# A change to a kernel

A Trainium2 kernel in Tile. Each change is traced through the code before it is run; then its result is given, and at the end why.

## The inputs

From the reference program:

~~~python
kernel_name = 'mk_gnn_preln_d1_gnn_r8_08bc4e'
_drawn_inputs = setup_inputs
def setup_inputs(seed: int=0):
    np.random.seed(seed)
    _w = jnp.asarray
    def _rec_inputs():
        import jax
        import jax.numpy as jnp
        _gk = jax.random.key(seed)
        x = -0.0003713 + 1 * jax.random.normal(jax.random.fold_in(_gk, 1), (12500, 128), jnp.float32)
        _s = jax.random.randint(jax.random.fold_in(_gk, 2), (200000,), 0, 12500, jnp.int32)
        _d = jax.random.randint(jax.random.fold_in(_gk, 3), (200000,), 0, 12500, jnp.int32)
        _loop = jnp.arange(12500, dtype=jnp.int32)
        src = jnp.concatenate([_s, _d, _loop])
        dst = jnp.concatenate([_d, _s, _loop])
        _o = jnp.argsort(dst, stable=True)
        src = src[_o]
        dst = dst[_o]
        edge_attr_48 = -4.21973e-05 + 0.999841 * jax.random.normal(jax.random.fold_in(_gk, 12), (412500, 48), jnp.float32)
        return (x, src, dst, edge_attr_48)
    x, src, dst, edge_attr_48 = _rec_inputs()
    def _L0_gnn_setup():
        import jax, jax.numpy as jnp
        import numpy as np
        N_NODES = 12500
        N_EDGES = 200000
        NODE_DIM = 128
        EDGE_DIM = 48
        GLOBAL_DIM = 64
        N_GRAPHS = 64
        HIDDEN = 256
        key = jax.random.key(seed)
        ks = jax.random.split(key, 9)
        nodes = jax.random.normal(ks[0], (N_NODES, NODE_DIM), dtype=jnp.float32)
        edges = jax.random.normal(ks[1], (N_EDGES, EDGE_DIM), dtype=jnp.float32)
        edge_index = jax.random.randint(ks[2], (2, N_EDGES), 0, N_NODES, dtype=jnp.int64)
        batch = jnp.sort(jax.random.randint(ks[3], (N_NODES,), 0, N_GRAPHS, dtype=jnp.int64))
        graph_globals = jax.random.normal(ks[4], (N_GRAPHS, GLOBAL_DIM), dtype=jnp.float32)
        in_dim = NODE_DIM + EDGE_DIM + GLOBAL_DIM
        s1 = 1.0 / np.sqrt(in_dim)
        s2 = 1.0 / np.sqrt(HIDDEN)
        W1 = jax.random.uniform(ks[5], (in_dim, HIDDEN), minval=-s1, maxval=s1, dtype=jnp.float32)
        b1 = jax.random.uniform(ks[6], (HIDDEN,), minval=-s1, maxval=s1, dtype=jnp.float32)
        W2 = jax.random.uniform(ks[7], (HIDDEN, NODE_DIM), minval=-s2, maxval=s2, dtype=jnp.float32)
        b2 = jax.random.uniform(ks[8], (NODE_DIM,), minval=-s2, maxval=s2, dtype=jnp.float32)
        return {'nodes': nodes, 'edges': edges, 'edge_index': edge_index, 'batch': batch, 'graph_globals': graph_globals, 'W1': W1, 'b1': b1, 'W2': W2, 'b2': b2}
    _L0_gnn_all = _L0_gnn_setup()
    _L0_gnn_in = {k: v for k, v in _L0_gnn_all.items() if k in ('graph_globals', 'W1', 'b1', 'W2', 'b2')}
    del _L0_gnn_all
    return {'x': x, 'src': src, 'dst': dst, 'edge_attr_48': edge_attr_48, 'L0_gnn_graph_globals': _L0_gnn_in['graph_globals'], 'L0_gnn_W1': _L0_gnn_in['W1'], 'L0_gnn_b1': _L0_gnn_in['b1'], 'L0_gnn_W2': _L0_gnn_in['W2'], 'L0_gnn_b2': _L0_gnn_in['b2']}
def setup_inputs(seed=0):
    import zlib
    import numpy as np
    out = dict(_drawn_inputs(seed))
    spreads = {}
    factors = {'L0_gnn_b1': 4.149}
    for name, (base, spread) in spreads.items():
        noise = np.random.default_rng([zlib.crc32(name.encode()), seed]).standard_normal(out[name].shape)
        drawn = base * np.exp(spread * noise) if base else spread * noise
        out[name] = jnp.asarray(drawn.astype(out[name].dtype))
    for name, factor in factors.items():
        out[name] = (out[name] * factor).astype(out[name].dtype)
    return out
~~~

## The kernel

This version passes the check below.

~~~python
from contextlib import ExitStack
import concourse.bass as bass
import concourse.tile as tile
from concourse import mybir
from concourse.bass import ds
from concourse._compat import with_exitstack
F32 = mybir.dt.float32
I32 = mybir.dt.int32
AF = mybir.ActivationFunctionType
OP = mybir.AluOpType
AX = mybir.AxisListType
DVE = mybir.EngineType.DVE
PSUM = bass.MemoryType.PSUM
P = 128
EPS = 1e-5
@with_exitstack
def kernel_body(
    ctx: ExitStack,
    tc: tile.TileContext,
    x: bass.AP,
    dst: bass.AP,
    edge_attr: bass.AP,
    graph_globals: bass.AP,
    W1: bass.AP,
    b1: bass.AP,
    W2: bass.AP,
    b2: bass.AP,
    out: bass.AP,
):
    nc = tc.nc
    N, D = x.shape
    E, DE = edge_attr.shape
    G = graph_globals.shape[1]
    H = W1.shape[1]
    NH = H // P
    HI = 64
    K2 = HI + DE
    T = 6
    CE = P * T
    CG = 3
    GE = CG * CE
    W = 32
    BEFORE, STEP = 40, 24
    WG = STEP * (CG - 1) + W
    NCH = E // CE
    NGF = NCH // CG
    TAIL = E - NCH * CE
    assert NCH % CG == 0 and TAIL % T == 0 and 0 < TAIL
    TP = TAIL // T
    NG = NGF + 1
    PER = 11
    SPAN = GE * N * PER // E
    EACH = -(-SPAN // PER)
    NGP = -(-NG // PER) * PER
    HALF = GE * N // (2 * E)
    SLACK = 47
    def centre(g):
        return SPAN * (g // PER) + EACH * (g % PER) + HALF
    def low(g):
        return max(0, min(N - 1, centre(g) - SLACK))
    def high(g):
        return max(0, min(N - 1, centre(g) + SLACK))
    blocks = []
    n0 = 0
    if N % (4 * P):
        assert N % (4 * P) % 2 == 0 and N % (4 * P) <= 2 * P
        blocks.append((0, N % (4 * P) // 2, 2))
        n0 = N % (4 * P)
    while n0 < N:
        r = 4 if N - n0 > 4 * P else 2
        blocks.append((n0, P, r))
        n0 += r * P
    NBL = len(blocks)
    NS = NG // 2
    assert NG % 2 == 0
    ready = [max(g for g in range(NG) if low(g) - BEFORE < a + m * r) // 2 for a, m, r in blocks]
    parts = [(0, 30)]
    while parts[-1][0] + parts[-1][1] < NCH:
        c0 = parts[-1][0] + parts[-1][1]
        parts.append((c0, min(126, NCH - c0)))
    const = ctx.enter_context(tc.tile_pool(name="const", bufs=1))
    rel = const.tile([P, NCH, T], F32)
    relt = const.tile([P, T], F32)
    aggT = const.tile([DE, N + BEFORE + HI], F32)
    at_i = const.tile([1, NGP], I32)
    bad = const.tile([1, 1], I32)
    ident = const.tile([P, P], F32)
    iota = const.tile([P, HI], F32)
    ones = const.tile([P, 1], F32)
    eps = const.tile([P, 1], F32)
    over = const.tile([P, 1], F32)
    w1h = const.tile([D, H], F32)
    w1a = const.tile([P, H], F32)
    w1u = const.tile([G, H], F32)
    w2 = const.tile([P, NH, D], F32)
    b1_sb = const.tile([P, NH], F32)
    u = const.tile([G, 1], F32)
    b2_sb = const.tile([P, D], F32)
    bias = const.tile([P, NH], F32)
    def load_edges(e, c0, n):
        nc.sync.dma_start(
            e[:, :n], edge_attr[c0 * CE:(c0 + n) * CE].rearrange("(c p t) d -> p c (t d)", p=P, t=T))
    def load_tail(e):
        nc.sync.dma_start(e[:TP, 0], edge_attr[NCH * CE:E].rearrange("(p t) d -> p (t d)", t=T))
    def rows_of(ap, a, m, r):
        return ap[a:a + m * r].rearrange("(p r) d -> p (r d)", r=r)
    def by_rows(m):
        k = m - m % 16
        return [(0, k)] + ([(k, m)] if k < m else [])
    fast = ExitStack()
    with fast:
        ep = fast.enter_context(tc.tile_pool(name="edges", bufs=14))
        ohp = fast.enter_context(tc.tile_pool(name="oh", bufs=4))
        dp = fast.enter_context(tc.tile_pool(name="dst", bufs=2))
        xp = fast.enter_context(tc.tile_pool(name="x", bufs=4))
        mp = fast.enter_context(tc.tile_pool(name="mlp", bufs=2))
        ps_agg = fast.enter_context(tc.tile_pool(name="ps_agg", bufs=1, space=PSUM))
        ps_t = fast.enter_context(tc.tile_pool(name="ps_t", bufs=1, space=PSUM))
        ps_h = fast.enter_context(tc.tile_pool(name="ps_h", bufs=2, space=PSUM))
        ps_o = fast.enter_context(tc.tile_pool(name="ps_o", bufs=1, space=PSUM))
        one = fast.enter_context(tc.tile_pool(name="once", bufs=1))
        NACC = 4
        acc = [ps_agg.tile([P, 512], F32, name=f"ps{i}") for i in range(NACC)]
        NCK = 2 * len(parts) + 2
        chk = one.tile([P, NCK + 1], F32)
        offrow = one.tile([1, 126], F32)
        off = one.tile([126, 1], F32)
        mids = one.tile([1, NGP], I32)
        cen = one.tile([1, NGP], F32)
        dev = one.tile([1, NGP], F32)
        devc = one.tile([1, NGP], F32)
        edges, onehots, xs, scale, shift, xbs, ht, hids, pos, outs = ({} for _ in range(10))
        banks, dsts, reps = {}, {}, {}
        def load_dst(i):
            c0, rows = parts[i]
            di = dp.tile([126, CE], I32, name="di")
            md = dp.tile([126, 1], I32, name="md")
            with nc.allow_non_contiguous_dma(reason="one number a row"):
                nc.sync.dma_start(
                    md[:rows],
                    dst[c0 * CE:(c0 + rows) * CE].rearrange("(g e) -> g e", e=GE)[:, GE // 2:GE // 2 + 1]
                    .to_broadcast([rows // CG, CG]))
            nc.sync.dma_start(di[:rows], dst[c0 * CE:(c0 + rows) * CE].rearrange("(c e) -> c e", e=CE))
            dsts[i] = di, md
        def shift_dst(i):
            c0, rows = parts[i]
            di, md = dsts[i]
            sub = dp.tile([126, 1], F32, name="sub")
            nc.vector.tensor_tensor(sub[:rows], md[:rows], off[:rows], OP.add)
            df = dp.tile([126, CE], F32, name="df")
            nc.vector.tensor_scalar(df[:rows], di[:rows], sub[:rows], None, OP.subtract)
            dsts[i] = df
        def spread_dst(i, h):
            c0, rows = parts[i]
            dv = dsts[i].rearrange("c (p t) -> c t p", t=T)
            pt = ps_t.tile([P, 512], F32, name="pt")
            for t in range(3):
                nc.tensor.transpose(pt[:, t * rows:(t + 1) * rows], dv[:rows, 3 * h + t, :], ident[:rows, :rows])
            nc.scalar.copy(
                rel[:, c0:c0 + rows, 3 * h:3 * h + 3].rearrange("p c t -> p t c"),
                pt[:, :3 * rows].rearrange("p (t c) -> p t c", t=3))
        def outside(v, n, m, col):
            sc = mp.tile([P, CE], F32, name="sc")
            nc.scalar.activation(sc[:n, :m], v, AF.Relu, scale=-1.0, accum_out=chk[:n, col:col + 1])
            nc.scalar.activation(sc[:n, :m], v, AF.Relu, bias=over[:n], accum_out=chk[:n, col + 1:col + 2])
        def check_dst(i):
            rows = parts[i][1]
            outside(dsts[i][:rows], rows, CE, 2 * i)
        def load(g):
            e = ep.tile([P, CG, T * DE], F32, name="e")
            if g < NGF:
                load_edges(e, g * CG, CG)
            else:
                load_tail(e)
            edges[g] = e
        def onehot(s):
            oh = ohp.tile([P, 2, CG * T, W], F32, name="oh")
            n = 2 * CG if 2 * s + 1 < NGF else CG
            def compare(to, k, m, r):
                nc.vector.tensor_tensor(
                    to, iota[:k, None, :W].to_broadcast([k, m, W]), r[:, :, None].to_broadcast([k, m, W]), OP.is_equal)
            compare(oh.rearrange("p g n w -> p (g n) w")[:, :n * T], P, n * T,
                    rel[:, 2 * s * CG:2 * s * CG + n, :].rearrange("p c t -> p (c t)"))
            if n == CG:
                compare(oh[:TP, 1, :T], TP, T, relt[:TP])
            onehots[s] = oh
        def aggregate(s):
            es, oh, ps = (edges.pop(2 * s), edges.pop(2 * s + 1)), onehots.pop(s), acc[s % NACC]
            for i in range(CG * T):
                c, t = i // T, i % T
                for h in range(2):
                    if 2 * s + h < NGF:
                        k, at, last = P, STEP * c, CG * T
                    else:
                        k, at, last = TP, STEP, T
                    if i < last:
                        nc.tensor.matmul(
                            ps[HI * h:HI * h + DE, at:at + W], es[h][:k, c, t * DE:(t + 1) * DE], oh[:k, h, i, :],
                            start=(i == 0), stop=(i == last - 1), skip_group_check=True)
        def add(s):
            for h in range(2):
                g = 2 * s + h
                _, v = nc.values_load_multi_w_load_instructions(
                    at_i[0:1, g:g + 1], engines=[DVE], min_val=low(g), max_val=high(g),
                    skip_runtime_bounds_check_because="clamped to these on the chip")
                a, w = (0, WG) if g < NGF else (STEP, W)
                to = aggT[:DE, ds(v[0] + a, w)]
                nc.vector.tensor_tensor(to, to, acc[s % NACC][HI * h:HI * h + DE, a:a + w], OP.add)
        def load_x(j):
            a, m, r = blocks[j]
            xt = xp.tile([P, 4, D], F32, name="xt")
            xv = xt.rearrange("p r d -> p (r d)")[:, :r * D]
            for p0, p1 in by_rows(m):
                nc.sync.dma_start(xv[p0:p1], rows_of(x, a + p0 * r, p1 - p0, r))
            xs[j] = xt
        def stats(j):
            a, m, r = blocks[j]
            st = mp.tile([P, 4, 6], F32, name="st")
            mv = mp.tile([P, 4, 2], F32, name="mv")
            for q in range(r):
                nc.vector.bn_stats(st[:m, q, :], xs[j][:m, q, :])
            for q in range(r):
                nc.vector.bn_aggr(mv[:m, q, :], st[:m, q, :])
            scale[j] = st, mv
        def root(j):
            a, m, r = blocks[j]
            st, mv = scale[j]
            sc = mp.tile([P, 4], F32, name="sc4")
            nc.scalar.activation(sc[:m, :r], mv[:m, :r, 1], AF.Sqrt, bias=eps[:m])
            scale[j] = sc, mv
        def factors(j):
            a, m, r = blocks[j]
            sc, mv = scale[j]
            sh = mp.tile([P, 4], F32, name="sh4")
            nc.vector.reciprocal(sc[:m, :r], sc[:m, :r])
            nc.vector.scalar_tensor_tensor(sh[:m, :r], mv[:m, :r, 0], -1.0, sc[:m, :r], OP.mult, OP.mult)
            scale[j], shift[j] = sc, sh
        def plus_b2(j):
            a, m, r = blocks[j]
            xb = mp.tile([P, 4, D], F32, name="xb", bufs=4)
            nc.gpsimd.tensor_tensor(xb[:m, :r], xs[j][:m, :r], b2_sb[:m, None, :].to_broadcast([m, r, D]), OP.add)
            xbs[j] = xb
        def normal(j):
            a, m, r = blocks[j]
            xn = mp.tile([P, 4, D], F32, name="xn")
            for q in range(r):
                nc.scalar.activation(xn[:m, q], xs[j][:m, q], AF.Relu,
                                     bias=shift[j][:m, q:q + 1], scale=scale[j][:m, q:q + 1])
            ht[j] = xn
        def turn(j):
            a, m, r = blocks[j]
            pt = ps_t.tile([P, 512], F32, name="pt")
            for q in range(r):
                nc.tensor.transpose(pt[:, q * m:(q + 1) * m], ht[j][:m, q], ident[:m, :m])
            ht[j] = pt
        def keep(j):
            a, m, r = blocks[j]
            hT = mp.tile([P, 4 * P], F32, name="hT")
            nc.scalar.copy(hT[:, :m * r].rearrange("d (p r) -> d r p", r=r),
                           ht[j][:, :m * r].rearrange("d (r p) -> d r p", r=r))
            ht[j] = hT
        def bank(j, h):
            n = blocks[j][1] * blocks[j][2]
            small = n <= 256
            if h == 0 or not small:
                banks[j] = ps_h.tile([P, 512], F32, name="ph")
            return n, small, banks[j][:, 256 * h * small:256 * h * small + n]
        def first_h(j):
            for h in range(NH):
                n, small, ph = bank(j, h)
                nc.tensor.matmul(ph, w1h[:, h * P:(h + 1) * P], ht[j][:, :n], start=(h == 0 or not small),
                                 stop=False, skip_group_check=True)
                hids[j, h] = ph
        def repeat(j):
            a, m, r = blocks[j]
            rp = mp.tile([P, 4 * P], F32, name="rp")
            nc.scalar.copy(rp[HI:K2, :m * r], aggT[:DE, BEFORE + a:BEFORE + a + m * r])
            reps[j] = rp
        def first_a(j):
            a, m, r = blocks[j]
            n = m * r
            two = j in reps
            for q in range(0, n, 256):
                w = min(256, n - q)
                for h in range(NH):
                    if h and two:
                        nc.tensor.matmul(hids[j, h][:, q:q + w], w1a[HI:K2, h * P:(h + 1) * P], reps[j][HI:K2, q:q + w],
                                         start=False, stop=True, skip_group_check=True)
                    else:
                        c = BEFORE + a + q
                        nc.tensor.matmul(hids[j, h][:, q:q + w], w1a[:DE, h * P:(h + 1) * P], aggT[:DE, c:c + w],
                                         start=False, stop=True, skip_group_check=True)
        def relu(j):
            a, m, r = blocks[j]
            hids[j] = mp.tile([P, NH, 4, P], F32, name="hid")
            for h in range(NH):
                nc.scalar.activation(hids[j][:, h, :r, :m], hids.pop((j, h)).rearrange("h (p r) -> h r p", r=r),
                                     AF.Relu, bias=bias[:, h:h + 1])
        def second(j):
            a, m, r = blocks[j]
            pos[j] = ps_o.tile([P, 4, D], F32, name="po")
            for q in range(r):
                for h in range(NH):
                    nc.tensor.matmul(pos[j][:m, q], hids[j][:, h, q, :m], w2[:, h], start=(h == 0), stop=(h == NH - 1))
        def result(j):
            a, m, r = blocks[j]
            ot = mp.tile([P, 4, D], F32, name="ot", bufs=3)
            nc.vector.tensor_tensor(ot[:m, :r], pos[j][:m, :r], xbs[j][:m, :r], OP.add)
            outs[j] = ot
        def store(j):
            a, m, r = blocks[j]
            ov = outs[j].rearrange("p r d -> p (r d)")[:, :r * D]
            for p0, p1 in by_rows(m):
                nc.sync.dma_start(rows_of(out, a + p0 * r, p1 - p0, r), ov[p0:p1])
        def load_weights():
            nc.gpsimd.dma_start(w1h, W1[0:D])
            nc.gpsimd.dma_start(w1a[0:DE], W1[D:D + DE])
            nc.gpsimd.dma_start(w1a[HI:K2], W1[D:D + DE])
            nc.gpsimd.dma_start(w1u, W1[D + DE:D + DE + G])
            with nc.allow_non_contiguous_dma(reason="a few hundred numbers, once"):
                nc.gpsimd.dma_start(b1_sb, b1.rearrange("(a p) -> p a", p=P))
                nc.gpsimd.dma_start(u, graph_globals[0:1].rearrange("a g -> g a"))
            nc.gpsimd.dma_start(w2, W2.rearrange("(a p) d -> p a d", p=P))
            nc.gpsimd.dma_start(b2_sb, b2[None, :].to_broadcast([P, D]))
        def bias_of_globals():
            pb = ps_o.tile([P, 4, D], F32, name="po")
            pv = pb.rearrange("p r d -> p (r d)")
            for h in range(NH):
                nc.tensor.matmul(pv[:, h:h + 1], w1u[:, h * P:(h + 1) * P], u, start=True, stop=True)
            nc.vector.tensor_tensor(bias, pv[:, :NH], b1_sb, OP.add)
        def places():
            mf = one.tile([1, NGP], F32)
            nc.vector.tensor_copy(mf, mids)
            nc.vector.tensor_tensor(dev, mf, cen, OP.subtract)
            nc.vector.tensor_scalar(devc, dev, float(-SLACK), float(SLACK), OP.max, OP.min)
            nc.vector.tensor_tensor(mf, devc, cen, OP.add)
            nc.vector.tensor_scalar(at_i, mf, 0.0, float(N - 1), OP.max, OP.min)
        def deviation():
            nc.vector.tensor_tensor(dev, dev, devc, OP.subtract)
            nc.vector.tensor_tensor(devc, dev, dev, OP.mult)
            nc.vector.tensor_reduce(chk[0:1, NCK:NCK + 1], devc[:, :NG], AX.X, OP.max)
        def tail_dst():
            di = one.tile([P, T], I32)
            md = one.tile([P, 1], I32)
            ta = NCH * CE
            with nc.allow_non_contiguous_dma(reason="84 numbers, once"):
                nc.sync.dma_start(di[:TP], dst[ta:E].rearrange("(p t) -> p t", t=T))
                nc.sync.dma_start(md[:TP], dst[None, ta + TAIL // 2:ta + TAIL // 2 + 1].to_broadcast([TP, 1]))
            sub = one.tile([P, 1], F32)
            nc.vector.tensor_scalar(sub[:TP], md[:TP], float(STEP - BEFORE), None, OP.add)
            nc.vector.tensor_scalar(relt[:TP], di[:TP], sub[:TP], None, OP.subtract)
            outside(relt[:TP], TP, T, 2 * len(parts))
        def verdict():
            worst = one.tile([P, 1], F32)
            nc.vector.tensor_reduce(worst, chk, AX.X, OP.max)
            pw = ps_o.tile([P, 4, D], F32, name="po")
            pv = pw.rearrange("p r d -> p (r d)")
            nc.tensor.matmul(pv[0:1, :1], worst, ones, start=True, stop=True)
            nc.vector.tensor_scalar(bad, pv[0:1, :1], 0.0, 1.0, OP.max, OP.min)
        AHEAD = 10
        EARLY = 2
        with tc.manual_schedule():
            load_dst(0)
            nc.gpsimd.memset(mids, 0)
            with nc.allow_non_contiguous_dma(reason="a number a group, once"):
                nc.scalar.dma_start(
                    mids[:, :NGF],
                    dst[:NGF * GE].rearrange("(a g e) -> a g e", a=1, e=GE)[:, :, GE // 2])
                nc.scalar.dma_start(
                    mids[:, NGF:NG], dst[None, NCH * CE + TAIL // 2:NCH * CE + TAIL // 2 + 1])
            nc.gpsimd.iota(offrow, pattern=[[0, 42], [STEP, CG]], base=-BEFORE, channel_multiplier=0,
                           allow_small_or_imprecise_dtypes=True)
            nc.gpsimd.memset(ones, 1.0)
            nc.gpsimd.memset(ident, 0.0)
            nc.gpsimd.affine_select(out=ident, in_=ident, compare_op=OP.not_equal, fill=1.0, base=0,
                                    pattern=[[-1, P]], channel_multiplier=1)
            nc.gpsimd.iota(iota, pattern=[[1, HI]], base=0, channel_multiplier=0,
                           allow_small_or_imprecise_dtypes=True)
            nc.gpsimd.iota(cen, pattern=[[SPAN, NGP // PER], [EACH, PER]], base=HALF, channel_multiplier=0,
                           allow_small_or_imprecise_dtypes=True)
            ZN = 16
            zw = -(-aggT.shape[1] // ZN)
            def zero(i):
                nc.gpsimd.memset(aggT[:, i * zw:min((i + 1) * zw, aggT.shape[1])], 0.0)
            zero(0)
            nc.gpsimd.memset(eps, EPS)
            nc.gpsimd.memset(over, float(1 - W))
            nc.gpsimd.memset(chk, 0.0)
            warm = one.tile([P, 1], F32)
            nc.scalar.activation(warm, eps, AF.Sqrt, bias=eps)
            for ps in acc:
                nc.vector.memset(ps[:, :WG], 0.0)
            po = ps_o.tile([P, 4, D], F32, name="po")
            pv = po.rearrange("p r d -> p (r d)")
            nc.tensor.matmul(pv[:126, :1], offrow, ones[0:1], start=True, stop=True)
            nc.vector.tensor_copy(off, pv[:126, :1])
            for g in range(2):
                load(g)
            shift_dst(0)
            spread_dst(0, 0)
            spread_dst(0, 1)
            load_x(0)
            load_dst(1)
            for g in range(2, AHEAD):
                load(g)
            onehot(0)
            places()
            for g in range(1, EARLY):
                onehot(g)
            load_weights()
            check_dst(0)
            todo = {}
            def at_step(g, f, *a):
                todo.setdefault(g, []).append((f, a))
            start = [r + 2 for r in ready]
            start[0] += 2
            at_step(start[0] - 1, bias_of_globals)
            at_step(2, deviation)
            for i in range(1, len(parts)):
                need = parts[i][0] // (2 * CG)
                s0 = max(1, need - 7)
                if i > 1:
                    at_step(max(1, need - 15), load_dst, i)
                at_step(s0, shift_dst, i)
                at_step(s0 + 1, spread_dst, i, 0)
                at_step(s0 + 1, spread_dst, i, 1)
                at_step(s0 + 2, check_dst, i)
            at_step(NS - 20, tail_dst)
            at_step(NS - 10, verdict)
            for i in range(1, ZN):
                at_step(max(1, (11 * i - 10) // 2), zero, i)
            for j in range(NBL):
                s = start[j]
                last = NBL - j if j >= NBL - 2 else 0
                n = max(0, s - 8) if not last else start[NBL - 3] - 5 + last % 2
                if j:
                    at_step(max(0, n - 4), load_x, j)
                at_step(n, stats, j)
                at_step(n + 1, root, j)
                at_step(n + 1, factors, j)
                at_step(n + 2, normal, j)
                at_step(n + 2, plus_b2, j)
                if not last:
                    at_step(s - 1, turn, j)
                    at_step(s - 1, keep, j)
                    if blocks[j][2] == 4:
                        at_step(s, repeat, j)
                    at_step(s, first_h, j)
                    at_step(s, first_a, j)
                    at_step(s, relu, j)
                    at_step(s + 1, second, j)
                    at_step(s + 2, result, j)
                    at_step(s + 3, store, j)
            x1, x2 = NBL - 2, NBL - 1
            for g, f, j in ((NS - 3, turn, x1), (NS - 3, keep, x1), (NS - 1, turn, x2), (NS - 1, keep, x2),
                            (NS - 1, first_h, x1), (NS - 1, first_h, x2),
                            (NS, first_a, x1), (NS, relu, x1), (NS + 1, first_a, x2), (NS + 1, relu, x2),
                            (NS + 1, second, x1), (NS + 1, result, x1), (NS + 1, store, x1),
                            (NS + 1, second, x2), (NS + 1, result, x2), (NS + 1, store, x2)):
                at_step(g, f, j)
            for s in range(max(todo) + 1):
                for g in (2 * s + AHEAD, 2 * s + AHEAD + 1):
                    if g < NG:
                        load(g)
                for f, a in todo.get(s, []):
                    f(*a)
                if s < NS:
                    aggregate(s)
                if 0 < s <= NS:
                    add(s - 1)
                if s + EARLY < NS:
                    onehot(s + EARLY)
    isbad = nc.values_load(bad[0:1, 0:1], min_val=0, max_val=1,
                           skip_runtime_bounds_check_because="clamped to 0..1 on the chip")
    with tc.If(isbad >= 1):
        WA = HI
        BA = 100
        assert N % BA == 0
        with tc.tile_pool(name="any", bufs=1) as ap, tc.tile_pool(
            name="ps_any", bufs=1, space=PSUM
        ) as pp:
            lo_row = ap.tile([1, NCH + 1], I32, name="lo_row")
            hi_row = ap.tile([1, NCH + 1], I32, name="hi_row")
            nc.gpsimd.memset(aggT, 0.0)
            def limits(df, rows, c0):
                sp = ap.tile([P, 2], F32, name="sp")
                nc.vector.tensor_reduce(sp[:rows, 0:1], df, AX.X, OP.min)
                nc.vector.tensor_reduce(sp[:rows, 1:2], df, AX.X, OP.max)
                nc.vector.tensor_scalar(sp[:rows], sp[:rows], 0.0, float(N - 1), OP.max, OP.min)
                for s, row in ((0, lo_row), (1, hi_row)):
                    pr = pp.tile([1, P], F32, name="pr")
                    nc.tensor.transpose(pr[:, :rows], sp[:rows, s:s + 1], ident[:rows, :rows])
                    nc.vector.tensor_copy(row[:, c0:c0 + rows], pr[:, :rows])
                return sp
            for c0 in range(0, NCH, P):
                rows = min(P, NCH - c0)
                di = ap.tile([P, CE], I32, name="di2")
                nc.sync.dma_start(di[:rows], dst[c0 * CE:(c0 + rows) * CE].rearrange("(c e) -> c e", e=CE))
                df = ap.tile([P, CE], F32, name="df2")
                nc.vector.tensor_copy(df[:rows], di[:rows])
                sp = limits(df[:rows], rows, c0)
                nc.vector.tensor_scalar(df[:rows], df[:rows], sp[:rows, 0:1], None, OP.subtract)
                dv = df.rearrange("c (p t) -> c t p", t=T)
                for t in range(T):
                    pt = pp.tile([P, P], F32, name="pt2")
                    nc.tensor.transpose(pt[:, :rows], dv[:rows, t, :], ident[:rows, :rows])
                    nc.scalar.copy(rel[:, c0:c0 + rows, t], pt[:, :rows])
            ta = NCH * CE
            d1 = ap.tile([1, TAIL], I32, name="d1")
            nc.sync.dma_start(d1, dst[None, ta:E])
            f1 = ap.tile([1, TAIL], F32, name="f1")
            nc.vector.tensor_copy(f1, d1)
            sp = limits(f1, 1, NCH)
            nc.vector.tensor_scalar(f1, f1, sp[0:1, 0:1], None, OP.subtract)
            for t in range(T):
                pt = pp.tile([P, P], F32, name="pt2")
                nc.tensor.transpose(pt[:TP, :1], f1.rearrange("c (p t) -> c t p", t=T)[:, t, :], ident[:1, :1])
                nc.scalar.copy(relt[:TP, t:t + 1], pt[:TP, :1])
            def windows(e, r_view, c, k):
                lo, hi = [nc.values_load(row[0:1, c], min_val=0, max_val=N - 1,
                                         skip_runtime_bounds_check_because="clamped to 0..N-1 on the chip")
                          for row in (lo_row, hi_row)]
                r = ap.tile([P, T], F32, name="r")
                nc.vector.tensor_scalar(r[:k], r_view, float(WA), None, OP.add)
                with tc.For_i(lo, hi + 1, WA) as at:
                    at = nc.s_assert_within(at, 0, N - 1, skip_runtime_bounds_check_because="at most hi")
                    nc.vector.tensor_scalar(r[:k], r[:k], float(-WA), None, OP.add)
                    oh = ap.tile([P, T, WA], F32, name="oh2")
                    nc.vector.tensor_tensor(oh[:k], iota[:k, None, :].to_broadcast([k, T, WA]),
                                            r[:k, :, None].to_broadcast([k, T, WA]), OP.is_equal)
                    ps = pp.tile([DE, WA], F32, name="ps2")
                    for t in range(T):
                        nc.tensor.matmul(ps, e[:k, t * DE:(t + 1) * DE], oh[:k, t, :],
                                         start=(t == 0), stop=(t == T - 1))
                    to = aggT[:DE, ds(at + BEFORE, WA)]
                    nc.vector.tensor_tensor(to, to, ps, OP.add)
            with tc.For_i(0, NCH, 1) as c:
                e = ap.tile([P, T * DE], F32, name="e2")
                nc.sync.dma_start(e, edge_attr[ds(c * CE, CE)].rearrange("(p t) d -> p (t d)", t=T))
                windows(e, rel[:, ds(c, 1), :].rearrange("p c t -> p (c t)"), ds(c, 1), P)
            e = ap.tile([P, 1, T * DE], F32, name="e3")
            load_tail(e)
            windows(e[:, 0], relt[:TP], slice(NCH, NCH + 1), TP)
            with tc.For_i(0, N, BA) as a:
                xt = ap.tile([P, D], F32, name="xt2")
                nc.sync.dma_start(xt[:BA], x[ds(a, BA)])
                st = ap.tile([P, 6], F32, name="st2")
                mv = ap.tile([P, 2], F32, name="mv2")
                sc = ap.tile([P, 1], F32, name="sc2")
                sh = ap.tile([P, 1], F32, name="sh2")
                nc.vector.bn_stats(st[:BA], xt[:BA])
                nc.vector.bn_aggr(mv[:BA], st[:BA])
                nc.scalar.activation(sc[:BA], mv[:BA, 1:2], AF.Sqrt, bias=eps[:BA])
                nc.vector.reciprocal(sc[:BA], sc[:BA])
                nc.vector.scalar_tensor_tensor(sh[:BA], mv[:BA, 0:1], -1.0, sc[:BA], OP.mult, OP.mult)
                xn = ap.tile([P, D], F32, name="xn2")
                nc.scalar.activation(xn[:BA], xt[:BA], AF.Relu, bias=sh[:BA], scale=sc[:BA])
                pt = pp.tile([P, P], F32, name="pt2")
                nc.tensor.transpose(pt[:, :BA], xn[:BA], ident[:BA, :BA])
                hT = ap.tile([P, BA], F32, name="hT2")
                nc.scalar.copy(hT, pt[:, :BA])
                ag = ap.tile([P, BA], F32, name="ag2")
                nc.vector.tensor_copy(ag[:DE], aggT[:, ds(a + BEFORE, BA)])
                hid = ap.tile([P, NH, BA], F32, name="hid2")
                for h in range(NH):
                    ph = pp.tile([P, BA], F32, name="ph2")
                    nc.tensor.matmul(ph, w1h[:, h * P:(h + 1) * P], hT, start=True, stop=False)
                    nc.tensor.matmul(ph, w1a[:DE, h * P:(h + 1) * P], ag[:DE], start=False, stop=True)
                    nc.scalar.activation(hid[:, h], ph, AF.Relu, bias=bias[:, h:h + 1])
                po = pp.tile([P, D], F32, name="po2")
                for h in range(NH):
                    nc.tensor.matmul(po[:BA], hid[:, h], w2[:, h], start=(h == 0), stop=(h == NH - 1))
                ot = ap.tile([P, D], F32, name="ot2")
                nc.vector.tensor_tensor(ot[:BA], po[:BA], xt[:BA], OP.add)
                nc.vector.tensor_tensor(ot[:BA], ot[:BA], b2_sb[:BA], OP.add)
                nc.sync.dma_start(out[ds(a, BA)], ot[:BA])
_INS = ["x", "dst", "edge_attr_48", "L0_gnn_graph_globals", "L0_gnn_W1", "L0_gnn_b1", "L0_gnn_W2", "L0_gnn_b2"]
_OUTS = [((12500, 128), "float32")]
def kernel(**inputs):
    import numpy as _np
    import concourse.bacc as _bacc
    import concourse.tile as _tile
    from concourse import mybir as _mybir
    from concourse.bass_utils import run_bass_kernel_spmd as _run
    nc = _bacc.Bacc("TRN2", target_bir_lowering=False, num_devices=1)
    arrays, args = {}, []
    for name in _INS:
        a = _np.ascontiguousarray(inputs[name])
        arrays[f"in_{name}_dram"] = a
        args.append(nc.dram_tensor(f"in_{name}_dram", a.shape, _mybir.dt.from_np(a.dtype), kind="ExternalInput").ap())
    for i, (shape, dtype) in enumerate(_OUTS):
        dt = _mybir.dt.from_np(_np.dtype(dtype))
        args.append(nc.dram_tensor(f"out_{i}_dram", shape, dt, kind="ExternalOutput").ap())
    with _tile.TileContext(nc) as tc:
        kernel_body(tc, *args)
    r = _run(nc, [arrays], core_ids=[0])
    got = tuple(r.results[0][f"out_{i}_dram"] for i in range(len(_OUTS)))
    return got[0]
~~~

## The check

Each version is built for the chip and then run in the instruction-level simulator with its race detector on. The run must end, and the outputs must be finite and agree with the reference within bounds. A version can fail by a data race, a semaphore race, a deadlock, NaN or inf, wrong values, a read of memory that it has not written, or a refusal by the build. The simulator fills memory that was never written with NaN and refuses most reads of bytes that still belong to an earlier tile. Tile gives a tile its slot at its first write; tiles of one tag take their slots in the order in which the code first writes them, while other ready work may be reordered; a deadlock over slots is found when the kernel is built. The race detector takes semaphore waits and drains, with what follows from them, as order. Queue order serves between TensorE's matmuls and transposes, except in the row-tile case below; on another engine it does not order a compute instruction's write after an earlier compute instruction's read, whatever the distance. It also counts as data races, when nothing orders them, two engines on one PSUM bank and 32-partition quadrant, reads included; two matmuls from different row tiles of one tiling mode into one bank and quadrant; and two Pool instructions in which different Q7 cores both read or both write the same 16 partitions, the cores being counted from each operand's start partition. A wait on an engine's compute instruction covers its earlier compute instructions. Most reads of SBUF or PSUM bytes last written under another tensor's name are refused, padding included.

## Change 1, to the kernel above

~~~diff
--- before.py
+++ after.py
@@ -131,16 +131,16 @@
         devc = one.tile([1, NGP], F32)
         edges, onehots, xs, scale, shift, xbs, ht, hids, pos, outs = ({} for _ in range(10))
         banks, dsts, reps = {}, {}, {}
-        def load_dst(i):
+        def load_dst(i, by):
             c0, rows = parts[i]
             di = dp.tile([126, CE], I32, name="di")
             md = dp.tile([126, 1], I32, name="md")
+            nc.sync.dma_start(di[:rows], dst[c0 * CE:(c0 + rows) * CE].rearrange("(c e) -> c e", e=CE))
             with nc.allow_non_contiguous_dma(reason="one number a row"):
-                nc.sync.dma_start(
+                by.dma_start(
                     md[:rows],
                     dst[c0 * CE:(c0 + rows) * CE].rearrange("(g e) -> g e", e=GE)[:, GE // 2:GE // 2 + 1]
                     .to_broadcast([rows // CG, CG]))
-            nc.sync.dma_start(di[:rows], dst[c0 * CE:(c0 + rows) * CE].rearrange("(c e) -> c e", e=CE))
             dsts[i] = di, md
         def shift_dst(i):
             c0, rows = parts[i]
@@ -153,7 +153,8 @@
         def spread_dst(i, h):
             c0, rows = parts[i]
             dv = dsts[i].rearrange("c (p t) -> c t p", t=T)
-            pt = ps_t.tile([P, 512], F32, name="pt")
+            pool, name = (ps_o, "po") if h and not i else (ps_t, "pt")
+            pt = pool.tile([P, 512], F32, name=name)
             for t in range(3):
                 nc.tensor.transpose(pt[:, t * rows:(t + 1) * rows], dv[:rows, 3 * h + t, :], ident[:rows, :rows])
             nc.scalar.copy(
@@ -184,9 +185,11 @@
             if n == CG:
                 compare(oh[:TP, 1, :T], TP, T, relt[:TP])
             onehots[s] = oh
-        def aggregate(s):
-            es, oh, ps = (edges.pop(2 * s), edges.pop(2 * s + 1)), onehots.pop(s), acc[s % NACC]
-            for i in range(CG * T):
+        def aggregate(s, part):
+            es, oh, ps = (edges[2 * s], edges[2 * s + 1]), onehots[s], acc[s % NACC]
+            if part:
+                del edges[2 * s], edges[2 * s + 1], onehots[s]
+            for i in range(part * CG * T // 2, (part + 1) * CG * T // 2):
                 c, t = i // T, i % T
                 for h in range(2):
                     if 2 * s + h < NGF:
@@ -298,7 +301,7 @@
                                      AF.Relu, bias=bias[:, h:h + 1])
         def second(j):
             a, m, r = blocks[j]
-            pos[j] = ps_o.tile([P, 4, D], F32, name="po")
+            pos[j] = ps_o.tile([P, 512], F32, name="po").rearrange("p (r d) -> p r d", r=4)
             for q in range(r):
                 for h in range(NH):
                     nc.tensor.matmul(pos[j][:m, q], hids[j][:, h, q, :m], w2[:, h], start=(h == 0), stop=(h == NH - 1))
@@ -323,8 +326,7 @@
             nc.gpsimd.dma_start(w2, W2.rearrange("(a p) d -> p a d", p=P))
             nc.gpsimd.dma_start(b2_sb, b2[None, :].to_broadcast([P, D]))
         def bias_of_globals():
-            pb = ps_o.tile([P, 4, D], F32, name="po")
-            pv = pb.rearrange("p r d -> p (r d)")
+            pv = ps_o.tile([P, 512], F32, name="po")
             for h in range(NH):
                 nc.tensor.matmul(pv[:, h:h + 1], w1u[:, h * P:(h + 1) * P], u, start=True, stop=True)
             nc.vector.tensor_tensor(bias, pv[:, :NH], b1_sb, OP.add)
@@ -353,14 +355,13 @@
         def verdict():
             worst = one.tile([P, 1], F32)
             nc.vector.tensor_reduce(worst, chk, AX.X, OP.max)
-            pw = ps_o.tile([P, 4, D], F32, name="po")
-            pv = pw.rearrange("p r d -> p (r d)")
+            pv = ps_o.tile([P, 512], F32, name="po")
             nc.tensor.matmul(pv[0:1, :1], worst, ones, start=True, stop=True)
             nc.vector.tensor_scalar(bad, pv[0:1, :1], 0.0, 1.0, OP.max, OP.min)
         AHEAD = 10
         EARLY = 2
         with tc.manual_schedule():
-            load_dst(0)
+            load_dst(0, nc.scalar)
             nc.gpsimd.memset(mids, 0)
             with nc.allow_non_contiguous_dma(reason="a number a group, once"):
                 nc.scalar.dma_start(
@@ -390,82 +391,89 @@
             nc.scalar.activation(warm, eps, AF.Sqrt, bias=eps)
             for ps in acc:
                 nc.vector.memset(ps[:, :WG], 0.0)
-            po = ps_o.tile([P, 4, D], F32, name="po")
-            pv = po.rearrange("p r d -> p (r d)")
+            pv = ps_o.tile([P, 512], F32, name="po")
             nc.tensor.matmul(pv[:126, :1], offrow, ones[0:1], start=True, stop=True)
             nc.vector.tensor_copy(off, pv[:126, :1])
-            for g in range(2):
-                load(g)
             shift_dst(0)
             spread_dst(0, 0)
             spread_dst(0, 1)
+            for g in range(4):
+                load(g)
             load_x(0)
-            load_dst(1)
-            for g in range(2, AHEAD):
+            for g in range(4, 6):
                 load(g)
-            onehot(0)
+            load_dst(1, nc.sync)
+            for g in range(6, 8):
+                load(g)
+            load_x(1)
+            for g in range(8, AHEAD):
+                load(g)
+            for s in range(EARLY):
+                onehot(s)
             places()
-            for g in range(1, EARLY):
-                onehot(g)
             load_weights()
             check_dst(0)
             todo = {}
-            def at_step(g, f, *a):
-                todo.setdefault(g, []).append((f, a))
+            def at_half(h, f, *a):
+                todo.setdefault(h, []).append((f, a))
             start = [r + 2 for r in ready]
-            start[0] += 2
-            at_step(start[0] - 1, bias_of_globals)
-            at_step(2, deviation)
+            start[0] += 1
+            at_half(2 * start[0] - 1, bias_of_globals)
+            at_half(5, deviation)
             for i in range(1, len(parts)):
                 need = parts[i][0] // (2 * CG)
-                s0 = max(1, need - 7)
+                s0 = 2 * max(2, need - 7)
                 if i > 1:
-                    at_step(max(1, need - 15), load_dst, i)
-                at_step(s0, shift_dst, i)
-                at_step(s0 + 1, spread_dst, i, 0)
-                at_step(s0 + 1, spread_dst, i, 1)
-                at_step(s0 + 2, check_dst, i)
-            at_step(NS - 20, tail_dst)
-            at_step(NS - 10, verdict)
+                    at_half(2 * max(1, need - 15), load_dst, i, nc.sync)
+                at_half(s0, shift_dst, i)
+                at_half(s0 + 1, spread_dst, i, 0)
+                at_half(s0 + 2, spread_dst, i, 1)
+                at_half(s0 + 3, check_dst, i)
+            at_half(2 * NS - 40, tail_dst)
+            at_half(2 * NS - 20, verdict)
             for i in range(1, ZN):
-                at_step(max(1, (11 * i - 10) // 2), zero, i)
+                at_half(max(4, 11 * i - 10), zero, i)
             for j in range(NBL):
-                s = start[j]
+                s = 2 * start[j]
                 last = NBL - j if j >= NBL - 2 else 0
-                n = max(0, s - 8) if not last else start[NBL - 3] - 5 + last % 2
-                if j:
-                    at_step(max(0, n - 4), load_x, j)
-                at_step(n, stats, j)
-                at_step(n + 1, root, j)
-                at_step(n + 1, factors, j)
-                at_step(n + 2, normal, j)
-                at_step(n + 2, plus_b2, j)
+                n = s - (6, 8)[j] if j < 2 else s - 12
+                if last:
+                    n = 2 * start[NBL - 3] - 10 + 2 * (last % 2)
+                if j > 1:
+                    at_half(max(0, n - 10), load_x, j)
+                at_half(n, stats, j)
+                at_half(n + 2, root, j)
+                at_half(n + 3, factors, j)
+                at_half(n + 4, normal, j)
+                at_half(n + 4, plus_b2, j)
                 if not last:
-                    at_step(s - 1, turn, j)
-                    at_step(s - 1, keep, j)
+                    t = min(2 * start[j - 1] + 5, s - 2) if j else s - 1
+                    at_half(t, turn, j)
+                    at_half(t, keep, j)
                     if blocks[j][2] == 4:
-                        at_step(s, repeat, j)
-                    at_step(s, first_h, j)
-                    at_step(s, first_a, j)
-                    at_step(s, relu, j)
-                    at_step(s + 1, second, j)
-                    at_step(s + 2, result, j)
-                    at_step(s + 3, store, j)
-            x1, x2 = NBL - 2, NBL - 1
-            for g, f, j in ((NS - 3, turn, x1), (NS - 3, keep, x1), (NS - 1, turn, x2), (NS - 1, keep, x2),
-                            (NS - 1, first_h, x1), (NS - 1, first_h, x2),
-                            (NS, first_a, x1), (NS, relu, x1), (NS + 1, first_a, x2), (NS + 1, relu, x2),
-                            (NS + 1, second, x1), (NS + 1, result, x1), (NS + 1, store, x1),
-                            (NS + 1, second, x2), (NS + 1, result, x2), (NS + 1, store, x2)):
-                at_step(g, f, j)
-            for s in range(max(todo) + 1):
+                        at_half(s, repeat, j)
+                    at_half(s, first_h, j)
+                    at_half(s, first_a, j)
+                    at_half(s, relu, j)
+                    at_half(s + 3, second, j)
+                    at_half(s + 6, result, j)
+                    at_half(s + 7, store, j)
+            x1, x2, h = NBL - 2, NBL - 1, 2 * NS
+            for g, f, j in ((h - 5, turn, x1), (h - 5, keep, x1), (h - 2, turn, x2), (h - 2, keep, x2),
+                            (h - 1, first_h, x1), (h - 1, first_h, x2),
+                            (h, first_a, x1), (h, relu, x1), (h + 2, first_a, x2), (h + 2, relu, x2),
+                            (h + 2, second, x1), (h + 2, result, x1), (h + 2, store, x1),
+                            (h + 2, second, x2), (h + 2, result, x2), (h + 2, store, x2)):
+                at_half(g, f, j)
+            for s in range(max(todo) // 2 + 1):
                 for g in (2 * s + AHEAD, 2 * s + AHEAD + 1):
                     if g < NG:
                         load(g)
-                for f, a in todo.get(s, []):
-                    f(*a)
-                if s < NS:
-                    aggregate(s)
+                for part in range(2):
+                    for f, a in todo.get(2 * s + part, []):
+                        f(*a)
+                    if s < NS:
+                        aggregate(s, part)
                 if 0 < s <= NS:
                     add(s - 1)
                 if s + EARLY < NS:
~~~

### Trace

1. The hunks in order.
 - `load_dst(i, by)`: `di` is loaded first on sync, and `md` on the queue passed in. Pool `dp`.
 - `spread_dst`: part 0, h=1 uses tag `po` of `ps_o` instead of `pt`.
 - `aggregate(s, part)`: the 18 steps of i are split into 0..8 and 9..17. Banks `acc[s % 4]`.
 - `second`, `bias_of_globals`, `verdict` and the `off` matmul: `po` is now [P, 512], the same 2 KiB.
 - Prologue: loads reordered, `load_x(1)` moved forward.
 - `at_step` becomes `at_half`, with new times. This touches tags `po`, `pt`, `ph`, `xn`, `xb`, `xt`, `hT`, `hid`, `ot`, and aggT zeroing.

2. Constants. CE=768, GE=2304, NCH=537, NGF=179, TAIL=84, TP=14, NG=180, NS=90. SPAN=768, EACH=70, HALF=34. Blocks: (0,106,2), then 23 of 512 rows, then two of 256, so NBL=26. `ready[j]` takes the largest g with centre(g) < end+87, halved.
 - j=0: end 212, g=3, ready 1, start 4 after `+= 1`.
 - j=1: g=11, start 7. j=2: g=18, start 11. j=3: g=25, start 14.

3. `load_dst`. `di` and `md` are separate tiles, and both are written before `shift_dst` reads them. A DMA from scalar is legal. `md[:rows]` and its source keep their shapes. Tile places the waits, so the new queue removes no order.

4. `spread_dst(0, 1)` on `po`: does it meet a live tile? The earlier `po` is read by `nc.vector.tensor_copy(off, ...)`, issued before it. The new tile is read by `nc.scalar.copy` at once, and the next `po` is at half 7. Three transposes of 30 columns fit in 512. Closed.

5. `aggregate`. Part 0 gives i=0..8 and part 1 gives 9..17, with start at i=0 and stop at 17. Other matmuls between the halves go to `ph`, `po` or `pt` banks, not to this accumulator. For the tail (h=1, s=89) `last`=6, so all of it is in part 0. `del` runs in part 1 only. `add(s - 1)` follows both parts. Partition ranges 0..47 and 64..111 are different quadrants, so one `first_mm` does not clear the other group's bits. Closed.

6. Part 1 of dst: need=5, s0=4, so shift 4, spreads 5 and 6, check 7. `onehot(5)` is the first to read chunk 30 and is issued at the end of step 3, after half 7. The last part is (534,3): need 89, s0=164, spreads 165 and 166, while `onehot(89)` comes at step 87. Its check at 167 falls after `verdict`, but good data give zero there.

7. Zeroing: zw=ceil(12604/16)=788. `zero(1)` at half 4 covers columns from 788, first touched by adds of groups near 11, at step 6. `zero(15)` at 155 covers columns from 11820, touched near g=169, at step 85. Order holds.

8. `first_a` at 2*start: the pair `ready` is added at the end of step ready+1, which is before start=ready+2. `bias_of_globals` at 7 comes before `relu(0)` at 8. Block 0: stats 2, root 4, factors 5, normal 6, turn 7. Block 1: stats 6, turn min(13,12)=12. Both x tiles are loaded earlier.

9. `xt` (4 slots): x4 has start 18, n=24, load at half 14. Slot 0 was last read by `plus_b2(0)` at 6. `xb` (4): xb(25) at 172 needs xb(21), whose result is at 166. Fine.

10. `xn` (2 slots), end of run: start[23]=88 (g=172), so normal(23) is at 168, normal(24) at 170 and normal(25) at 172, while turn(23) is at min(173,174)=173. Does ACT then wait on later-issued work? normal(25) waits for turn(23) on TensorE. That transpose needs only xn(23) and a `pt` that keep(22) has freed, and nothing queued before it on TensorE needs normal(25). No per-engine cycle. The old times had the same shape (normal(25) at step 86, turn(23) at 87) in a version that passed, so a release coming later in code order is not itself fatal.

11. `po` has one slot (`ps_o`, bufs=1). It is now live from `at_half(s + 3, second, j)` to `at_half(s + 6, result, j)`, three halves. Consecutive blocks are at least 6 halves apart, so the next `second` comes no earlier than s+9. The end: block 23 has s=176, result at 182, appended ahead of `second` of x1 at 182. Blocks against each other are clean.

12. Does `verdict` at half 2*90-20=160 fall inside such an interval? It would if s+3 < 160 <= s+6, so for start 77 or 78. Block 20 ends at 212+10240=10452, giving the bound centre < 10539. centre(150)=9984+490+34=10508 qualifies; centre(151)=10578 does not. So ready=75, start=77, s=154: `second(20)` at 157, `result(20)` at 160.

13. Order inside half 160: `at_half(2 * NS - 20, verdict)` is appended before the loop over j, so `verdict` is emitted before `result(20)`. The sequence is:
 - TensorE, half 157: `second(20)` fills `po`.
 - TensorE, half 160: `nc.tensor.matmul(pv[0:1, :1], worst, ones, ...)` first-writes a new `po`, so it needs the slot released by `result(20)`.
 - VectorE, half 160: `tensor_scalar(bad, pv[0:1, :1], ...)` needs that matmul.
 - VectorE, behind it: `result(20)` reads the old `po`.
 
 VectorE's queue is strict FIFO by the Trainium skill's PSUM page, and the block is under `tc.manual_schedule()`, read here as keeping the written order per engine. The cycle is closed: matmul waits for result, result sits behind tensor_scalar, tensor_scalar waits for matmul. Unlike step 10, both ends are on one engine.

14. Old times as a cross-check: start 77 gave second at step 78, result at 79 and verdict at 80, so the slot was free. The new spacing of result created the overlap.

15. Remaining `po` users: `off` and `bias_of_globals` (half 7, before `second(0)` at 11) do not overlap. `ph`: blocks 24 and 25 at 179 take both slots after relu(23) at 176. `hT`: keep(25) at 178 reuses hT(23), read at 176. `hid`: relu(25) at 182 reuses hid(23), read at 179. All close.

16. Weighing: one fault found, the single `po` slot requested by `verdict` while block 20's result is still queued behind it on VectorE. It does not depend on data, and should be found when the kernel is built. The only doubt is whether manual scheduling lets `result(20)` pass ahead of `bad`. The forecast is a deadlock over slots.

Verdict before the run: it deadlocks (chance of passing: 10 in 100).

### Result

The version deadlocked.

~~~text
DeadlockException: Deadlock detected!
Tile xb_5895 (needed by I-5896, InstTensorTensor from kernel.py::244) is waiting for a slot of tag 'xb' (without tag= or offset=, a tile's tag is its name) of pool 'mlp' (bufs=4); all of that tag's slots are held by xb_5080, xb_5276, xb_5555, xb_5833.
Tile po_5532 (needed by I-5533, InstMatmult from kernel.py::359) is waiting for a slot of tag 'po' (without tag= or offset=, a tile's tag is its name) of pool 'ps_o' (bufs=1); all of that tag's slots are held by po_5425.
If the tiles on a line above must be live at the same time, raise bufs= for their tag or give some of them another tag.
  line 602, in kernel: with _tile.TileContext(nc) as tc:
~~~

## Trying a fix

Steps 12 and 13 found this fault: `po_5532` at line 359 is `verdict`'s tile, and `po_5425` is block 20's. The `xb` line follows from it: `xb_5895` is block 24's, and its slot needs `xb_5080`, released by the stuck `result(20)`. Half 161 lies free between `result(20)` and `second(21)`.

~~~diff
--- before.py
+++ after.py
@@ -431,5 +431,5 @@
                 at_half(s0 + 3, check_dst, i)
             at_half(2 * NS - 40, tail_dst)
-            at_half(2 * NS - 20, verdict)
+            at_half(2 * NS - 19, verdict)
             for i in range(1, ZN):
                 at_half(max(4, 11 * i - 10), zero, i)
~~~

Block 20's `result` is now emitted at half 160, before `verdict` at 161, so its VectorE read frees the single `po` slot. Block 21 starts at 80, and its `second` comes only at 163, behind `tensor_scalar(bad, ...)`. With `result(20)` done, block 24's `xb` gets its slot. No tile is added. The remaining risk is an error that the deadlock hid, perhaps around the late `xn` and `ot` tiles, but their releases count out without a cycle. Chance of passing: 88 in 100.

The patched version passed the check.

The run confirms that the build no longer deadlocks and that the outputs hold; the patched version was not run on a chip. The patch cures the fault: `verdict` reaches VectorE after `result(20)` and before `second(21)` writes `po`. It gives up nothing of the change and costs no slot. Putting `verdict` on another tag whose tiles are free at that half is another place to mend.

## Why change 1 failed

A new tile of a one-slot tag waits for the release of the tile that holds the slot, as the message shows. Its consumer must therefore not stand ahead of that tile's last reader on one engine. That written order is kept under `manual_schedule` is inferred from the deadlock, since its code is not printed. Before the change, `result(20)` ran at step 79 and `verdict` at step 80.

On a chip. The build stops while the instructions are being ordered, so no program exists and nothing reaches a chip.

The trace in hindsight. Steps 12 and 13 decided it, and their numbers recount correctly. The message confirms the `po` pair, and the pass of the patched version, which only moves `verdict` behind `result(20)`, bears the cycle out. That settles the doubt in step 16 whether `result(20)` could pass ahead of `bad`.

Step 7 is off in two places. "groups near 11, at step 6": with the centre 664 and the slack 47, group 9 can already reach column 790, past 788, and is added at step 5. "near g=169, at step 85": group 167 can reach column 11820 and is added at step 84. Both still follow their zeroing at halves 4 and 155.

Step 10 names the wrong release: the last `pt` before `turn(23)` at 173 is that of `spread_dst(5, 1)` at 166, freed by its own `nc.scalar.copy`, not the one that `keep(22)` freed at 165. That copy also stands before `normal(25)`, so no cycle arises.

Step 13 rested on a reading of `tc.manual_schedule()`, whose code is not printed. The trace did not foresee the secondary `xb` line.

The order noted in step 6 remains in the patched version: `verdict` at 161 still precedes the last part's check at 167. The kernel before the change had it too, at steps 80 and 84.

To carry over. When a hand-written schedule moves a first write or a last reader of a tile, list the users of its tag by time and, at equal times, by the order of appending. For each new tile that needs a held slot, check that nothing which waits for its first write stands before the last reader of the tile that holds the slot, on that reader's engine. With one slot the holder is the tile just before; with n slots it is an earlier one, and a chain of waits over several engines can close the same cycle.
